# A change to a kernel

A Trainium2 kernel in raw Bass. Each change is traced through the code before it is run; then its result is given, and at the end why.

## The inputs

From the reference program:

~~~python
kernel_name = 'mk_recurrent_d1_jaxref_r4_57a778'
~~~

The reference program's inputs, by name, type and shape:

~~~text
L0_attn_x: float32 [16, 512, 256]
L0_attn_ln0_w: float32 [256]
L0_attn_ln0_b: float32 [256]
L0_attn_ln1_w: float32 [256]
L0_attn_ln1_b: float32 [256]
L0_attn_ln2_w: float32 [256]
L0_attn_ln2_b: float32 [256]
L0_attn_time_decay: float32 [256]
L0_attn_time_first: float32 [256]
L0_attn_tmk: float32 [256]
L0_attn_tmv: float32 [256]
L0_attn_tmr: float32 [256]
L0_attn_Wk: float32 [256, 256]
L0_attn_Wv: float32 [256, 256]
L0_attn_Wr: float32 [256, 256]
L0_attn_Wo: float32 [256, 256]
L0_attn_cmk: float32 [256]
L0_attn_cmr: float32 [256]
L0_attn_Wfk: float32 [1024, 256]
L0_attn_Wfr: float32 [256, 256]
L0_attn_Wfv: float32 [256, 1024]
L0_ffn_Wg: float32 [256, 8]
L0_ffn_W1: float32 [8, 256, 512]
L0_ffn_W2: float32 [8, 512, 256]
~~~

## The kernel

This version passes the check below. Parts that the changes do not touch are left out, as marked.

~~~python
# ... lines 1 to 3 stand in the diff
F32 = mybir.dt.float32
I32 = mybir.dt.int32
F32R = mybir.dt.float32r
ALU = mybir.AluOpType
ACT = mybir.ActivationFunctionType
AX_X = mybir.AxisListType.X
ds = bass.ds
P = 128
ROUTER_ROUNDS = 3
BIT_ROUND = 4
# ... lines 14 to 19 stand in the diff
class Steps:
    def __init__(self, eng, sem, per_run, run, waited):
        self.eng, self.sem, self.per_run, self.run, self.waited = eng, sem, per_run, run, waited
        self.k = 0
    def then(self, ins):
        ins.then_inc(self.sem, 1)
        self.k += 1
        return self.k
    def wait(self, k=None):
        self.eng.wait_ge(self.sem, self.run * self.per_run + (self.k if k is None else k))
        if not isinstance(self.run, int):
            self.eng.sem_inc(self.waited)
    def end(self):
        assert self.k == self.per_run, (self.k, self.per_run)
def rwkv_times_moe(nc, x, xT, vec, ln0_w, ln0_b, WkT, WvT, WrT, WoT, WfkT, WfrT, WfvT, Wg, W1, W2,
                   consts, tile_iota, token_ids, pad_rows, sorted_list, xs_rows, out):
    T, C = x.shape
    SEQ = 512
    NB = T // SEQ
    CH = C // P
    J = SEQ // P
    NTILE = T // P
    HID = WfkT.shape[1]
    HC = HID // P
    E, _, F = W1.shape
    FK = F // P
    CAP = max(1, T // E)
    EPS = 1e-5
    NT = sorted_list.shape[0] // P
    NCH = NTILE // J
    LT = NTILE // (NB - LIST_ROUND)
# ... lines 51 to 56 stand in the diff
            return ctx.enter_context(nc.semaphore(name))
        s_ring = sb("s_ring", [P, 4 * J * C])
        vecs = sb("vecs", [P, CH, len(PARAMS)])
        V = {n: i for i, n in enumerate(PARAMS)}
        wneg = sb("wneg", [P, CH])
        half_w = sb("half_w", [P, CH])
        half_u = sb("half_u", [P, CH])
        w0_bc = sb("w0_bc", [P, C])
        b0_bc = sb("b0_bc", [P, C])
        cst = sb("cst", [P, 5, P])
        ident, esum, eprefix, prefix, ones = (cst[:, i, :] for i in range(5))
        stats0 = sb("stats0", [P, NTILE, 2])
        info = sb("info", [P, NTILE, 4])
        place = sb("place", [P, NTILE], I32)
        expert_at = sb("expert_at", [1, NT], I32)
        stats_cur = sb("stats_cur", [P, J, 2])
        place_cur = sb("place_cur", [P, LT], I32)
        info_cur = sb("info_cur", [P, LT, 4], I32)
        bnst = sb("bnst", [P, J, 6])
        bnst0 = sb("bnst0", [P, J, 6])
        mv0 = sb("mv0", [P, J, 2])
        mv1 = sb("mv1", [P, J, 2])
        mv2 = sb("mv2", [P, J, 2])
        cf1 = sb("cf1", [P, 2, J])
        cf2 = sb("cf2", [P, 2, J])
# ... lines 82 to 91 stand in the diff
            assert at[0] <= ARENA
            return arena[:, at[0] - n:at[0]]
        first_dead = at[0]
        mixA = part(3 * CH * SEQ).rearrange("p (m c t) -> p m c t", m=3, c=CH)
        kvs = part(3 * CH * SEQ).rearrange("p (m c t) -> p m c t", m=3, c=CH)
        E1 = part(CH * SEQ).rearrange("p (c t) -> p c t", c=CH)
        E2 = part(CH * SEQ).rearrange("p (c t) -> p c t", c=CH)
        qb = [part(SEQ) for _ in range(CH)]
        pp = [part(SEQ + 1) for _ in range(CH)]
        lb = [part(SEQ + 1) for _ in range(CH)]
        yy = [part(SEQ + 1) for _ in range(CH)]
        att = part(CH * SEQ).rearrange("p (c t) -> p c t", c=CH)
        dmix = part(CH * SEQ).rearrange("p (c t) -> p c t", c=CH)
# ... lines 105 to 120 stand in the diff
        NE = NTILE * E
        def routing(n=NE):
            nonlocal ra
            ra += n
            assert ra <= DESK
            return desk[:, ra - n:ra]
        logits, probs, work, pexp, selT, oneT, win, mask8 = (routing() for _ in range(8))
        small = routing(8 * NTILE)
        mvA = routing(2 * NTILE)
        wg_sb = routing(CH * E)
        wgc = routing(CH * E)
        erev = routing(E)
        gate = routing(NTILE)
        reset = routing(NE)
        ids_sb = routing(NTILE).bitcast(I32)
        tiny = routing(64)
        iota_sb = routing(NT)
        tw = routing(NT * E)
        w2_sb = desk[:, 0:E * CH * F]
        w1_sb = arena[:, first_dead:first_dead + E * CH * F]
        rc = [first_dead + E * CH * F]
        def ring(n, depth):
            rc[0] += n * depth
            assert rc[0] <= moe_end
            return [arena[:, rc[0] - n * (d + 1):rc[0] - n * d] for d in range(depth)]
        rows = ring(2 * C, RING)
# ... lines 147 to 153 stand in the diff
        row_idx = [sb(f"row_idx{i}", [P, 1], I32) for i in range(RING)]
        s_idx = sb("s_idx", [P, RING], I32)
        out_idx = [sb(f"out_idx{i}", [P, 1], I32) for i in range(RING)]
        info_t = [sb(f"info_t{i}", [P, 4]) for i in range(RING)]
        psT = ctx.enter_context(nc.psum_tensor("psT", [P, 2, 512], F32))
        psM = ctx.enter_context(nc.psum_tensor("psM", [P, 3, 512], F32))
        psKV = ctx.enter_context(nc.psum_tensor("psKV", [P, 2, 512], F32))
        psR = ctx.enter_context(nc.psum_tensor("psR", [P, 512], F32))
# ... lines 162 to 174 stand in the diff
        def tile_row(b):
            return s_ring[:, ds((b & 3) * (J * C), J * C)]
        def wait_run(eng, s, value):
            eng.wait_ge(s, value)
            if not isinstance(value, int):
                eng.sem_inc(S["waited"])
        xT_k = xT.rearrange("(k p) t -> p k t", p=P)
        xrows = x.rearrange("(n p) c -> p n c", p=P)
        xs_store = xs_rows.rearrange("(n p) c -> p n c", p=P)
        y_ps = [psM[:, 2, 0:C], psR[:, 0:C]]
        def steps(eng, step, first=-3):
            for t in range(first, RING):
                step(t, t % RING, t // RING)
            with eng.Fori(1, NT // RING - 1) as g:
                for i in range(RING):
                    step(RING * g + i, i, g)
            for t in range(NT - RING, NT):
                step(t, t % RING, t // RING)
        block = ctx.enter_context(nc.Block())
        @block.sync
        def _(sp):
# ... lines 196 to 199 left out
            def load_channels(n):
                if n >= 2:
                    sp.wait_ge(S["logits_done"], n - 1)
                sp.dma_start(xta[n % 2], xT_k[:, :, n * SEQ:(n + 1) * SEQ]).then_inc(S[f"xta_in{n % 2}"], 16)
            def load_weights(ready, *pairs):
                for w_sb, w_dram in pairs:
                    sp.dma_start(w_sb, w_dram.rearrange("(k p) n -> p k n", p=P)).then_inc(S[ready], 16)
            def load_x(b):
                sp.dma_start(x_in, xrows[:, ds(b * J, J), :]).then_inc(S["x_in"], 16)
            def copy_x(b):
                sp.dma_start(xs_store[:, ds(b * J, J), 0:C], xrows[:, ds(b * J, J), :]).then_inc(S["x_out"], 16)
            def x_free(b):
                wait_run(sp, S["embedded"], b)
            def store_s(b):
                wait_run(sp, S["s_done"], b + 1)
                sp.dma_start(xs_store[:, ds(b * J, J), C:2 * C],
                             tile_row(b).rearrange("p (j c) -> p j c", j=J)).then_inc(S["s_out"], 16)
            load_tokens(0)
            sp.dma_start(x_in, xrows[:, 0:J, :]).then_inc(S["x_in"], 16)
            load_tokens(1)
            sp.dma_start(cst[:], consts[:, 0:5 * P].rearrange("p (i q) -> p i q", i=5)).then_inc(S["ident_in"], 16)
            sp.dma_start(wg_sb.rearrange("p (k e) -> p k e", k=CH),
                         Wg.rearrange("(k p) e -> p k e", p=P)).then_inc(S["wg_in"], 16)
            sp.dma_start(vecs[:], vec.rearrange("(c p) n -> p c n", p=P)).then_inc(S["params_in"], 16)
            sp.dma_start(w0_bc[:], ln0_w.partition_broadcast(P)).then_inc(S["params_in"], 16)
# ... lines 225 to 235 stand in the diff
            sp.dma_start(sorted_list, pad_rows).then_inc(S["pads_out"], 16)
            x_free(1)
            load_x(1)
            for n in (4, 5):
                load_tokens(n)
                load_channels(n)
            for b in range(ROUTER_ROUNDS):
                if b + 2 == 4:
                    store_s(0)
                    sp.wait_ge(S["s_out"], 16)
                x_free(b + 2)
                load_x(b + 2)
# ... lines 248 to 257 left out
            sp.wait_ge(S["routed"], 1)
            for e in range(E):
                sp.dma_start(w2_sb.rearrange("p (e k f) -> p e k f", e=E, k=FK)[:, e],
                             W2[e].rearrange("(k p) f -> p k f", p=P)).then_inc(S["w2_in"], 16)
# ... lines 262 to 264 left out
            sp.wait_ge(S["list_scattered"], 16 * NTILE)
            sp.dma_start(list_sb[:].rearrange("p n w -> p (n w)"),
                         sorted_list.rearrange("(p n) w -> p (n w)", p=P)).then_inc(S["list_in"], 16)
            sp.wait_ge(S["att_done"], CH * NB)
            for e in range(E):
                sp.dma_start(w1_sb.rearrange("p (e k f) -> p e k f", e=E, k=CH)[:, e],
                             W1[e].rearrange("(k p) f -> p k f", p=P)).then_inc(S["w1_in"], 16)
# ... lines 272 to 274 left out
        def _(pool):
# ... lines 276 to 279 left out
            def norm_scales(g, first, last):
                st = Steps(pool, S["pow_ready"], 8, g, S["waited"])
                n = slice(first * J, (last + 1) * J)
                mean, var, half = mv[:, n, 0], mv[:, n, 1], minus_half[:, n]
                scale0, offset0, r, offset = stats0[:, n, 0], stats0[:, n, 1], info[:, n, 2], info[:, n, 3]
# ... lines 285 to 301 left out
                st.then(pool.tensor_tensor(offset, sv[:, 2, n], r, ALU.mult))
                st.end()
            def add_to_list(b, half):
                wait_run(pool, S["list_cur"], b - (LIST_ROUND - 1))
                if isinstance(b, int) and b == LIST_ROUND:
                    pool.wait_ge(S["pads_out"], 16)
                for j in range(half * LT // 2, (half + 1) * LT // 2):
                    pool.indirect_dma_start(sorted_list[:, :], bass.IndirectOffsetOnAxis(place_cur[:, j:j + 1], axis=0),
                                            info_cur[:, j, :], None).then_inc(S["list_scattered"], 16)
            def rstd(b, stats, mv, lnw, cf, step, ready):
                st = Steps(pool, S[step], 2, b, S["waited"])
# ... lines 313 to 324 left out
            def zero_rows():
                pool.wait_ge(S["att_done"], CH * NB)
                for i in range(RING):
                    ins = pool.memset(rows[i], 0.0)
                ins.then_inc(S["rows_zeroed"], 1)
# ... lines 330 to 351 left out
            def gather(t, i, columns=slice(0, 2 * C), source=xs_rows[:, :]):
                wait_run(pool, S["idx_ready"], t + 1)
# ... lines 354 to 356 left out
            def gather_s(t):
                pool.wait_ge(S["s_idx_ready"], 1)
                pool.indirect_dma_start(rows[t][:, C:2 * C], None, xs_rows.rearrange("t (h c) -> (t h) c", h=2),
# ... lines 360 to 366 left out
            pool.wait_ge(S["rows_zeroed"], 1)
            for t in range(RING):
                gather(t, t, slice(0, C), x[:, :])
            pool.wait_ge(S["x_out"], 16 * NB)
            pool.wait_ge(S["s_out"], 16 * NB)
            for t in range(RING):
                gather_s(t)
            with pool.Fori(0, NT // RING - 1) as g:
                for i in range(RING):
                    scatter(RING * g + i, i)
                    gather(RING * g + (RING + i), i)
            for i in range(RING):
                scatter(NT - RING + i, i)
            for i in range(RING):
                pool.wait_ge(S[f"rows_out{i}"], 16 * (NT // RING))
        @block.scalar
        def _(act):
            act.wait_ge(S["params_in"], 48)
            act.activation(wneg[:], vecs[:, :, V["decay"]], ACT.Exp).then_inc(S["decay_exp"], 1)
            def norm0(b):
                wait_run(act, S["fetched"], b + 1)
                wait_run(act, S["x_in"], 16 * b + 16)
                for j in range(J):
                    ins = act.activation(x_in[:, j], x_in[:, j], ACT.Identity,
                                         scale=stats_cur[:, j, 0:1], bias=stats_cur[:, j, 1:2])
                ins.then_inc(S["x0_ready"], 1)
            def norm(b, cf, cf_ready, ready):
                wait_run(act, S[cf_ready], b + 1)
                xs = tile_row(b)
                for j in range(J):
                    ins = act.activation(hn[:, j], xs[:, j * C:(j + 1) * C], ACT.Identity,
                                         scale=cf[:, 0, j:j + 1], bias=cf[:, 1, j:j + 1])
                ins.then_inc(S[ready], 1)
            def affine(b, tr_done, w, bias, ready):
                wait_run(act, S[tr_done], b + 1)
                for c in range(CH):
                    act.activation(hT[:, c, 1:SEQ + 1], psT[:, c, :], ACT.Identity,
# ... lines 404 to 422 left out
            def take_kvr(b, lo, hi):
                if lo == 0 and not (isinstance(b, int) and b == 0):
                    wait_run(act, S["att_done"], 2 * b)
                for u in range(lo, hi):
                    act.wait_ge(S["proj_done"], b * (3 * CH) + (u + 1))
                    dst, src = kvs[:, u // CH, u % CH, :], psM[:, u % 3, :]
                    if u // CH == 2:
                        act.activation(dst, src, ACT.Tanh, scale=0.5).then_inc(S["kvr_ready"], 1)
                    else:
                        act.activation(dst, src, ACT.Copy).then_inc(S["kvr_ready"], 1)
# ... lines 433 to 439 left out
            def logs(b):
                for c in range(CH):
                    wait_run(act, S["state_done"], b * CH + (c + 1))
                    act.activation(lb[c][:, 1:SEQ + 1], lb[c][:, 1:SEQ + 1], ACT.Ln).then_inc(S["log_done"], 1)
# ... lines 444 to 451 left out
            def split_mix(b, c):
                wait_run(act, S["mixk_done"], CH * b + (c + 1))
                act.activation(mix_hi[:, c], kx[:, c], ACT.Copy).then_inc(S["mixk_hi"], 1)
            def relu(b, h):
                if h == 0:
                    wait_run(act, S["tr2_done"], b + 1)
                act.wait_ge(S["kf_done"], b * HC + (h + 1))
                act.activation(kf2[:, h], psM[:, h % 3, :], ACT.Relu).then_inc(S["relu_done"], 1)
            def square(b, h):
                act.wait_ge(S["relu_done"], b * HC + (h + 1))
                act.activation(kf2[:, h], kf2[:, h], ACT.Square).then_inc(S["sq_done"], 1)
            def sigmoid_fr(b):
                if not (isinstance(b, int) and b == 0):
                    wait_run(act, S["s_done"], b)
                for u in range(2):
                    act.wait_ge(S["fr_done"], 2 * b + (u + 1))
                    act.activation(sigf[:, u * 512:(u + 1) * 512], psM[:, (HC + u) % 3, :],
# ... lines 469 to 514 left out
            act.wait_ge(S["weights_in"], 16 * 4)
            act.activation(wfk_hi[:], wfk, ACT.Copy).then_inc(S["wfk_hi_done"], 1)
# ... lines 517 to 529 left out
            round_(NB - 2, further=False)
            round_(NB - 1, ahead=False)
            relus(NB - 1, 0, 1)
            for h in range(2, HC):
                squares(NB - 1, h - 2)
                relus(NB - 1, h)
            sigmoid_fr(NB - 1)
            squares(NB - 1, HC - 2, HC - 1)
            def xn(t, i, g):
                act.wait_ge(S[f"gathered{i}"], g * 16 + 16)
                wait_run(act, S["info_ready"], t + 1)
                if not (isinstance(t, int) and t < 2):
                    wait_run(act, S["turned"], t - 1)
# ... lines 543 to 554 stand in the diff
                wait_run(act, S["y_done"], t + 1)
# ... lines 556 to 568 stand in the diff
                pe.wait_ge(S["wg_in"], 16)
                for k in range(CH):
                    ins = pe.matmul(psR[:, 0:E], ones, wg_sb[:, k * E:(k + 1) * E], start=(k == 0), stop=(k == CH - 1))
                ins.then_inc(S["wg_mean"], 1)
                pe.wait_ge(S["wg_ready"], 1)
            def router(n, q, g):
                pe.wait_ge(S[f"xta_in{q % 2}"], g * 16 + 16)
                if not (isinstance(n, int) and n < 4):
                    wait_run(pe, S["logits_kept"], n - 3)
                for j in range(J):
                    for k in range(CH):
                        ins = pe.matmul(psR[:, (q * J + j) * E:(q * J + j + 1) * E], xta[q % 2][:, k, j * P:(j + 1) * P],
                                        wgc[:, k * E:(k + 1) * E], start=(k == 0), stop=(k == CH - 1))
# ... lines 582 to 587 left out
            def softmax(b, point):
                if point == 1:
# ... lines 590 to 592 left out
                    ins.then_inc(S["probs_turned"], 1)
# ... lines 594 to 609 left out
            def turn(b, ready, done):
                wait_run(pe, S[ready], b + 1)
                for c in range(CH):
                    for j in range(J):
                        ins = pe.transpose(psT[:, c, j * P:(j + 1) * P], hn[:, j, c * P:(c + 1) * P], ident)
# ... lines 615 to 622 left out
            def project(b, *ms):
                for m in ms:
                    w = (wk, wv, wr)[m]
# ... lines 626 to 629 left out
                    for c in range(CH):
# ... lines 631 to 640 left out
                        for k in range(CH):
                            ins = pe.matmul(psM[:, u % 3, :], w[:, k, c * P:(c + 1) * P], mixA[:, m, k, :],
                                            start=(k == 0), stop=(k == CH - 1))
                        ins.then_inc(S["proj_done"], 1)
            def project_out(b):
                wait_run(pe, S["att_done"], CH * b + CH)
                if not (isinstance(b, int) and b == 0):
                    wait_run(pe, S["relu_done"], HC * b)
                    wait_run(pe, S["sigf_done"], 2 * b - 1)
                for j in range(J):
                    for c in range(CH):
                        ins = pe.matmul(psM[:, 1 + j // 2, (j % 2) * C:(j % 2 + 1) * C],
                                        att[:, c, j * P:(j + 1) * P], wo[:, c, :], start=(c == 0), stop=(c == CH - 1))
                ins.then_inc(S["o_done"], 1)
            def hidden(b, extra, rnd):
                wait_run(pe, S["mixk_hi"], CH * b + CH)
                for h in range(HC):
# ... lines 658 to 663 left out
                    else:
                        pe.wait_ge(S["relu_done"], b * HC + (h - 2))
                    n = slice(h * P, (h + 1) * P)
                    for k in range(CH):
                        pe.matmul(psM[:, h % 3, :], wfk_hi[:, k, n], mix_hi[:, k, :],
                                  start=(k == 0), stop=False)
                        pe.matmul(psM[:, h % 3, :], wfk_lo[:, k, n], mix_hi[:, k, :],
# ... lines 671 to 673 left out
                    for k in range(CH):
                        ins = pe.matmul(psM[:, h % 3, :], wfk_hi[:, k, n], mix_lo[:, k, :],
                                        start=False, stop=(k == CH - 1))
                    ins.then_inc(S["kf_done"], 1)
                extra(rnd, 0)
            def receptance(b):
                wait_run(pe, S["mixr2_done"], b + 1)
                for u in range(2):
                    pe.wait_ge(S["relu_done"], b * HC + (HC + u - 2))
                    for j in (2 * u, 2 * u + 1):
                        for k in range(CH):
                            ins = pe.matmul(psM[:, (HC + u) % 3, (j % 2) * C:(j % 2 + 1) * C],
                                            mixB_r[:, k, j * P:(j + 1) * P], wfr[:, k, :],
                                            start=(k == 0), stop=(k == CH - 1))
                    ins.then_inc(S["fr_done"], 1)
            def channel_out(b, j):
                if j == 0:
                    pe.wait_ge(S["sq_done"], b * HC + HC)
                    if not (isinstance(b, int) and b == 0):
                        wait_run(pe, S["s_mult"], b)
                for h in range(HC):
                    ins = pe.matmul(psKV[:, j // 2, (j % 2) * C:(j % 2 + 1) * C], kf2[:, h, j * P:(j + 1) * P],
                                    wfv[:, h, :], start=(h == 0), stop=(h == HC - 1))
# ... lines 697 to 730 left out
            pe.wait_ge(S["proj_w_in"], 48)
# ... lines 732 to 735 left out
                round_(b, router_point)
            round_(ROUTER_ROUNDS, softmax)
            with pe.Fori(BIT_ROUND, SELECT_ROUND) as b:
                round_(b, sum_bit)
            round_(SELECT_ROUND, route)
            with pe.Fori(LIST_ROUND, NB - 1) as b:
                round_(b, nothing)
            round_(NB - 1, nothing, ahead=False)
            hidden(NB - 1, nothing, NB)
            receptance(NB - 1)
            channel_out(NB - 1, 0)
            channel_out(NB - 1, 1)
# ... lines 748 to 761 stand in the diff
                                        xnT[i % 2][:, k, :], start=(k == 0), stop=(k == CH - 1))
                ins.then_inc(S["h_done"], 1)
# ... lines 764 to 775 stand in the diff
                    turn_x(t + 2, (i + 2) % RING)
                if not isinstance(t, int) or t < NT - 1:
                    mlp_in(t + 1, (i + 1) % RING)
                mlp_out(t, i)
            turn_x(0, 0)
# ... lines 781 to 787 stand in the diff
            steps(pe, step, 0)
        @block.vector
        def _(v):
            v.memset(hT[:, :, 0:1], 0.0)
            for c in range(CH):
                v.memset(pp[c][:, 0:1], -1e38)
                v.memset(lb[c][:, 0:1], 0.0)
                ins = v.memset(yy[c][:, 0:1], 0.0)
            ins.then_inc(S["columns_set"], 1)
            v.wait_ge(S["columns_set"], 1)
            def decay_parts():
                v.wait_ge(S["decay_exp"], 1)
                v.tensor_scalar(half_w[:], wneg[:], 0.5, None, ALU.mult)
                v.tensor_scalar(wneg[:], wneg[:], -1.0, None, ALU.mult)
# ... lines 802 to 808 stand in the diff
                v.tensor_tensor(wfk_lo[:], wfk, wfk_hi[:].bitcast(F32), ALU.subtract).then_inc(S["halved"], 1)
                v.wait_ge(S["halved"], 1)
            def router_weights():
                v.wait_ge(S["wg_mean"], 1)
                for k in range(CH):
                    ins = v.scalar_tensor_tensor(wgc[:, k * E:(k + 1) * E], psR[:, 0:E], -1.0 / C,
                                                 wg_sb[:, k * E:(k + 1) * E], ALU.mult, ALU.add)
                ins.then_inc(S["wg_ready"], 1)
            def statistics(b, i, g):
                st = Steps(v, S["a_step"], 2, b, S["waited"])
                wait_run(v, S[f"xa_in{i}"], g * 16 + 16)
                for j in range(J):
# ... lines 821 to 827 left out
                st.then(v.tensor_copy(mvA[:, ds(b * (2 * J), 2 * J)], mv0[:].rearrange("p j s -> p (j s)")))
                st.wait()
                st.end()
            def keep_logits(n, q):
                wait_run(v, S["logits_done"], n + 4)
                v.tensor_copy(logits[:, ds(n * (J * E), J * E)], psR[:, q * J * E:(q + 1) * J * E]
# ... lines 834 to 842 left out
            def scores():
# ... lines 844 to 856 left out
                v.tensor_tensor(te(logits), te(logits), over_e(sm(6)), ALU.subtract).then_inc(S["route_exp_in"], 1)
            def probabilities():
# ... lines 859 to 867 left out
                assert R.k == R_PEXP, R.k
            def turned_probabilities():
                v.wait_ge(S["probs_turned"], 1)
# ... lines 871 to 901 left out
            def count_ties():
# ... lines 903 to 911 left out
                assert R.k == R_COUNTS, R.k
                R.then(v.tensor_tensor_scan(win, ones[:, 0:1].to_broadcast([P, SEQ]), work, 0.0, ALU.mult, ALU.add))
            def select():
# ... lines 915 to 917 left out
                R.then(v.tensor_tensor(tiny[:, 8:9], tiny[:, 7:8], psR[:, 1:2], ALU.subtract))
# ... lines 919 to 922 left out
                assert R.k == R_SEL, R.k
            def choose():
# ... lines 925 to 949 left out
                assert R.k == R_ONEHOT, R.k
            def keep_prefix():
                v.wait_ge(S["route_pe"], 3)
                R.then(v.tensor_copy(win, psR[:]))
                assert R.k == R_KEPT, R.k
            def place_tokens():
# ... lines 956 to 969 left out
                R.then(v.tensor_tensor(c8(4), c8(3), c8(2), ALU.subtract))
                R.wait()
                R.then(v.tensor_scalar(c8(5), c8(4), float(P), -1.0, ALU.mult, ALU.add))
                R.then(v.tensor_tensor(work, work, logits, ALU.subtract))
# ... lines 974 to 991 left out
                R.then(v.scalar_tensor_tensor(place[:], sm(4), float(NT), sm(5), ALU.mult, ALU.add))
                R.then(v.tensor_scalar(info[:, :, 1:2].rearrange("p t o -> p (t o)"), gate, 0.5, None, ALU.mult))
                tw3 = tw[0:1, :].rearrange("p (n e) -> p n e", e=E)
                R.then(v.tensor_tensor(tw3, iota_sb[0:1, :].rearrange("p (n o) -> p n o", o=1).to_broadcast([1, NT, E]),
                                       c8(3)[0:1, :].rearrange("p (o e) -> p o e", o=1).to_broadcast([1, NT, E]), ALU.is_ge))
                R.wait()
                R.then(v.tensor_reduce(win[0:1, 0:NT], tw3, AX_X, ALU.add))
                R.wait()
                R.then(v.tensor_scalar(expert_at[:], win[0:1, 0:NT], float(E - 1), float(CH * F), ALU.min, ALU.mult))
                R.wait()
                v.tensor_copy(tiny[:, 60:61], tiny[:, 0:1]).then_inc(S["routed"], 1)
                R.end()
            def list_part(b):
                n = b - LIST_ROUND
                if not (isinstance(b, int) and b == LIST_ROUND):
                    wait_run(v, S["list_scattered"], n * (16 * LT))
                v.tensor_copy(place_cur[:], place[:, ds(n * LT, LT)])
                v.tensor_copy(info_cur[:].rearrange("p t w -> p (t w)"),
                              info[:].rearrange("p t w -> p (t w)")[:, ds(n * (4 * LT), 4 * LT)].bitcast(I32)
                              ).then_inc(S["list_cur"], 1)
# ... lines 1012 to 1014 left out
            def fetch(b):
                if not (isinstance(b, int) and b == 0):
                    wait_run(v, S["x0_ready"], b)
                v.tensor_copy(stats_cur[:].rearrange("p j s -> p (j s)"),
                              stats0[:].rearrange("p t s -> p (t s)")[:, ds(b * (2 * J), 2 * J)]
                              ).then_inc(S["fetched"], 1)
            def moments(b, mv, st, ready):
                xs = tile_row(b)
                for j in range(J):
                    ins = v.bn_stats(bnst[:, j], xs[:, j * C:(j + 1) * C])
# ... lines 1025 to 1034 left out
            def mix(b, ready, step, outs):
                st = Steps(v, S[step], CH, b, S["waited"])
                for c in range(CH):
                    v.wait_ge(S[ready], CH * b + (c + 1))
                    st.then(v.tensor_tensor(dmix[:, c], hT[:, c, 1:SEQ + 1], hT[:, c, 0:SEQ], ALU.subtract))
                for i, (dst, m, done) in enumerate(outs):
                    for c in range(CH):
                        if i == 0:
                            st.wait(c + 1)
                        ins = v.scalar_tensor_tensor(dst[:, c], dmix[:, c], vecs[:, c, V[m]:V[m] + 1],
                                                     hT[:, c, 0:SEQ], ALU.mult, ALU.add)
# ... lines 1046 to 1055 left out
            def mix2(b):
                mix(b, "h2_ready", "mix2_step", [(kx, "cmk", "mixk_done"), (mixB_r, "cmr", "mixr2_done")])
                for c in range(CH):
                    v.wait_ge(S["mixk_hi"], CH * b + (c + 1))
                    ins = v.tensor_tensor(mix_lo[:, c], kx[:, c], mix_hi[:, c].bitcast(F32), ALU.subtract)
                ins.then_inc(S["mix2_done"], 1)
            def wkv_start(b):
                st = Steps(v, S["wkv_step"], WKV_STEPS, b, S["waited"])
                for c in range(CH):
                    v.wait_ge(S["kvr_ready"], b * (3 * CH) + (c + 1))
                    st.then(v.tensor_tensor_scan(pp[c][:, 1:SEQ + 1], wneg[:, c:c + 1].to_broadcast([P, SEQ]),
                                                 kvs[:, 0, c, :], -1e38, ALU.add, ALU.max))
                for c in range(CH):
                    st.wait(1 + c)
                    st.then(v.tensor_tensor(qb[c], pp[c][:, 0:SEQ], kvs[:, 0, c, :], ALU.subtract))
# ... lines 1071 to 1073 left out
            def wkv_state(b):
                v.wait_ge(S["exp_done"], 2 * b + 2)
                for c in range(CH):
                    v.tensor_tensor_scan(lb[c][:, 1:SEQ + 1], E1[:, c], E2[:, c], 0.0, ALU.mult, ALU.add
                                         ).then_inc(S["state_done"], 1)
            def wkv_gap(b):
                for c in range(CH):
                    wait_run(v, S["log_done"], b * CH + (c + 1))
                    v.tensor_tensor(qb[c], qb[c], lb[c][:, 0:SEQ], ALU.add).then_inc(S["gap_done"], 1)
            def wkv_mix(b):
# ... lines 1084 to 1088 left out
                for c in range(CH):
                    wait_run(v, S["past_done"], b * CH + (c + 1))
                    kept.append(st.then(v.tensor_scalar(pp[c][:, 1:SEQ + 1], E1[:, c], -0.5, 0.5, ALU.mult, ALU.add)))
# ... lines 1092 to 1095 left out
                for c in range(CH):
                    st.wait(fresh[c])
                    means.append(st.then(v.tensor_tensor_scan(yy[c][:, 1:SEQ + 1], pp[c][:, 1:SEQ + 1], E1[:, c],
                                                              0.0, ALU.mult, ALU.add)))
                news = []
                for c in range(CH):
                    st.wait(means[c])
                    news.append(st.then(v.scalar_tensor_tensor(val[:, c], val[:, c], 2.0, yy[c][:, 0:SEQ],
                                                               ALU.mult, ALU.subtract)))
# ... lines 1105 to 1111 left out
                for c in range(CH):
                    st.wait(steps_to[c])
                    sums.append(st.then(v.scalar_tensor_tensor(E2[:, c], yy[c][:, 0:SEQ], 2.0, E2[:, c],
# ... lines 1115 to 1141 left out
            def residual1(b):
# ... lines 1143 to 1145 left out
                v.tensor_tensor(xs, xs, psM[:, 1:3, :].rearrange("p b n -> p (b n)"), ALU.add).then_inc(S["x2_done"], 1)
# ... lines 1147 to 1158 left out
            over_j = lambda a: a[:].rearrange("p (o c) -> p o c", o=1).to_broadcast([P, J, C])
            def embed_scale(b):
# ... lines 1161 to 1163 left out
                v.tensor_tensor(x_in, x_in, over_j(w0_bc), ALU.mult).then_inc(S["scaled0"], 1)
            def embed_shift(b):
                wait_run(v, S["scaled0"], b + 1)
                v.tensor_tensor(tile_row(b).rearrange("p (j c) -> p j c", j=J), x_in, over_j(b0_bc), ALU.add
                                ).then_inc(S["embedded"], 1)
            def index_of(t):
                return list_sb[:, t, 0:1] if isinstance(t, int) else list_sb[:, ds(t, 1), 0:1].rearrange("p n w -> p (n w)")
            def take_index(t, i):
                v.tensor_copy(row_idx[i][:], index_of(t)).then_inc(S["idx_ready"], 1)
            def take_info(t, i):
                src = list_sb[:, t, :] if isinstance(t, int) else list_sb[:, ds(t, 1), :].rearrange("p n w -> p (n w)")
                v.tensor_copy(info_t[i][:], src.bitcast(F32)).then_inc(S["info_ready"], 1)
            def first_indices():
                v.wait_ge(S["list_in"], 16)
                for t in range(RING):
                    take_index(t, t)
                for t in range(3):
                    take_info(t, t)
                v.tensor_scalar(s_idx[:], list_sb[:, 0:RING, 0], 2.0, 1.0, ALU.mult, ALU.add
                                ).then_inc(S["s_idx_ready"], 1)
# ... lines 1184 to 1217 left out
            with v.Fori(BIT_ROUND, SELECT_ROUND) as b:
                round_(b, try_bit)
            round_(SELECT_ROUND, route)
            round_(LIST_ROUND, route)
            with v.Fori(LIST_ROUND + 1, NB - 2) as b:
                round_(b, listing)
            round_(NB - 2, listing, further=False)
            round_(NB - 1, listing, ahead=False, further=False)
            gate_out(NB - 2)
            residual2(NB - 2)
            def mlp_input(t, i):
                src = expert_at[0:1, t:t + 1] if isinstance(t, int) else expert_at[0:1, ds(t, 1)]
# ... lines 1230 to 1239 stand in the diff
                wait_run(v, S["tanh_done"], t + 1)
                if isinstance(t, int) and t < RING:
                    v.wait_ge(S[f"s_gathered{i}"], 16)
                v.tensor_copy(out_idx[i][:], index_of(t))
                st.then(v.scalar_tensor_tensor(out_t[i], y_ps[i % 2], info_t[i][:, 1:2],
                                               rows[i][:, C:2 * C], ALU.mult, ALU.mult))
                st.wait()
                st.then(v.scalar_tensor_tensor(th, th, 1.0, out_t[i], ALU.add, ALU.mult))
                st.wait()
# ... lines 1249 to 1254 stand in the diff
                    wait_run(v, S[f"rows_out{i}"], g * 16)
                combine(t, i, g)
                if not isinstance(t, int) or t < NT - RING:
                    take_index(t + RING, i)
                if not isinstance(t, int) or t < NT - 4:
                    take_info(t + 4, (i + 4) % RING)
# ... lines 1261 to 1270 stand in the diff
    import concourse.bacc as bacc
    from concourse.bass_utils import run_bass_kernel_spmd
    a = {k: np.asarray(v) for k, v in inputs.items()}
    x = np.ascontiguousarray(a["L0_attn_x"]).reshape(-1, a["L0_attn_x"].shape[-1])
    T, C = x.shape
    E = a["L0_ffn_Wg"].shape[1]
    names = dict(ln1_w="ln1_w", ln1_b="ln1_b", ln2_w="ln2_w", ln2_b="ln2_b", decay="time_decay",
                 first="time_first", tmk="tmk", tmv="tmv", tmr="tmr", cmk="cmk", cmr="cmr")
    p = np.arange(P)
    same = p[:, None] % E == p[None, :] % E
    consts = np.concatenate([
        p[:, None] == p[None, :], same, same & (p[:, None] < p[None, :]), p[:, None] <= p[None, :],
        np.ones((P, P)), np.broadcast_to(E - np.arange(E), (P, E))], axis=1).astype(np.float32)
    NT = T // P + E
    arrays = {
# ... lines 1286 to 1295 left out
        "tile_iota": np.arange(NT, dtype=np.float32)[None, :],
        "token_ids": np.arange(T, dtype=np.int32).reshape(T // P, P).T,
        "pad_rows": np.stack([T + np.arange(NT * P), *np.zeros((3, NT * P))], axis=1).astype(np.int32),
# ... lines 1299 to 1301 left out
    args = [nc.dram_tensor(n, v.shape, mybir.dt.from_np(v.dtype), kind="ExternalInput").ap() for n, v in feeds.items()]
    args.append(nc.dram_tensor("sorted_list", (NT * P, 4), I32, kind="Internal").ap())
    args.append(nc.dram_tensor("xs_rows", (T, 2 * C), F32, kind="Internal").ap())
    args.append(nc.dram_tensor("out_0_dram", (T, C), F32, kind="ExternalOutput").ap())
    rwkv_times_moe(nc, *args)
    r = run_bass_kernel_spmd(nc, [feeds], core_ids=[0])
    return r.results[0]["out_0_dram"].reshape(a["L0_attn_x"].shape)
~~~

## The check

Each version is built for the chip and then run in the instruction-level simulator with its race detector on. The run must end, and the outputs must be finite and agree with the reference within bounds. A version can fail by a data race, a semaphore race, a deadlock, NaN or inf, wrong values, a read of memory that it has not written, or a refusal by the build. The simulator fills memory that was never written with NaN and refuses most reads of bytes that still belong to an earlier tile.

## Change 1, to the kernel above

~~~diff
--- before.py
+++ after.py
@@ -1,3 +1,4 @@
+import math
 from contextlib import ExitStack
 import concourse.bass as bass
 from concourse import mybir
@@ -14,6 +15,7 @@
 SELECT_ROUND = BIT_ROUND + 7
 LIST_ROUND = SELECT_ROUND + 1
 RING = 6
+W2_DVE = 4
 R_PEXP, R_COUNTS, R_SEL, R_ONEHOT, R_KEPT, R_ALL = 9, 13, 18, 30, 31, 54
 WKV_STEPS = 16
 PARAMS = ["ln1_w", "ln1_b", "ln2_w", "ln2_b", "decay", "first", "tmk", "tmv", "tmr", "cmk", "cmr"]
@@ -51,6 +53,21 @@
     assert CH == 2 and J == 4 and E * NCH == P and NT >= NTILE + E - 1 and NT % RING == 0
     assert NB == 4 * (ROUTER_ROUNDS + 1) and BIT_ROUND == ROUTER_ROUNDS + 1 and NTILE % LT == 0
     with ExitStack() as ctx:
+        home = {}
+        def planned(name, shape, dt=F32):
+            words = math.prod(shape[1:])
+            home[name] = nc.bump_sbuf(4 * words)[0]
+            return nc.alloc_sbuf_tensor_at(name, shape, dt, offset=home[name])
+        def same_place(name, words, other, first=0):
+            return nc.alloc_sbuf_tensor_at(name, [P, words], F32R, offset=home[other] + 4 * first)
+        ARENA = 28169
+        DESK = 10240
+        arena = planned("arena", [P, ARENA])
+        desk = planned("desk", [P, DESK])
+        wk, wv, wr, wo = (planned(n, [P, CH, C]) for n in ("wk", "wv", "wr", "wo"))
+        mix_hi, mix_lo = (planned(n, [P, CH, SEQ], F32R) for n in ("mix_hi", "mix_lo"))
+        wfk_hi, wfk_lo = (planned(n, [P, CH, HID], F32R) for n in ("wfk_hi", "wfk_lo"))
+        assert home["wfk_lo"] + 4 * CH * HID == home["wk"] + 4 * E * CH * F
         def sb(name, shape, dt=F32):
             return ctx.enter_context(nc.sbuf_tensor(name, shape, dt))
         def sem(name):
@@ -82,10 +99,8 @@
         lnw1 = sb("lnw1", [P, 2, J])
         lnw2 = sb("lnw2", [P, 2, J])
         minus_half = sb("minus_half", [P, NTILE])
-        mix_hi, mix_lo = (sb(n, [P, CH, SEQ], F32R) for n in ("mix_hi", "mix_lo"))
-        wfk_hi, wfk_lo = (sb(n, [P, CH, HID], F32R) for n in ("wfk_hi", "wfk_lo"))
-        ARENA = 30217
-        arena = sb("arena", [P, ARENA])
+        w2_hi = same_place("w2_hi", E * CH * F, "wk")
+        w2_lo = same_place("w2_lo", E * CH * F, "desk")
         at = [0]
         def part(n):
             at[0] += n
@@ -105,16 +120,14 @@
         kx = part(CH * SEQ).rearrange("p (c t) -> p c t", c=CH)
         hT = part(CH * (SEQ + 1)).rearrange("p (c t) -> p c t", c=CH)
         hn = part(J * C).rearrange("p (j c) -> p j c", j=J)
+        x_in = part(J * C).rearrange("p (j c) -> p j c", j=J)
         moe_end = at[0]
-        x_in = part(J * C).rearrange("p (j c) -> p j c", j=J)
         mixB_r = part(CH * SEQ).rearrange("p (c t) -> p c t", c=CH)
         kf2 = part(HC * SEQ).rearrange("p (h t) -> p h t", h=HC)
         sigf = part(J * C)
-        wk, wv, wr, wo, wfr = (part(CH * C).rearrange("p (k n) -> p k n", k=CH) for _ in range(5))
+        wfr = part(CH * C).rearrange("p (k n) -> p k n", k=CH)
         wfk = kf2.rearrange("p h t -> p (h t)")[:, 0:CH * HID].rearrange("p (k n) -> p k n", k=CH)
         wfv = part(HC * C).rearrange("p (k n) -> p k n", k=HC)
-        DESK = 10240
-        desk = sb("desk", [P, DESK])
         xa = [desk[:, i * 1024:(i + 1) * 1024].rearrange("p (j c) -> p j c", j=J) for i in range(2)]
         xta = [desk[:, 2048 + i * 1024:3072 + i * 1024].rearrange("p (k t) -> p k t", k=CH) for i in range(2)]
         ra = 4096
@@ -147,7 +160,11 @@
         xn_t = ring(C, 2)
         xnT = [a.rearrange("p (k t) -> p k t", k=CH) for a in ring(C, 2)]
         w1_t = [a.rearrange("p (k f) -> p k f", k=CH) for a in ring(CH * F, 2)]
-        hT_t = [a.rearrange("p (f t) -> p f t", f=FK) for a in ring(F, 2)]
+        hT_rounded = same_place("hT_rounded", 4 * F, "arena", rc[0])
+        hT_hi = [hT_rounded[:, i * F:(i + 1) * F] for i in (0, 1)]
+        hT_lo = [hT_rounded[:, i * F:(i + 1) * F] for i in (3, 2)]
+        ring(F, 2)
+        hT_t = ring(F, 2)
         th_t = ring(C, 2)
         out_t = ring(C, RING)
         list_sb = sb("list_sb", [P, NT, 4], I32)
@@ -162,13 +179,13 @@
         names = """waited params_in ident_in consts_in xa_in0 xa_in1 xta_in0 xta_in1 weights_in proj_w_in wg_in halved
         a_step a_stats logits_done logits_kept wg_mean wg_ready decay_exp pool_const columns_set
         var_ready pow_ready bit_step bit_counted bit_summed route_step route_pe route_exp_in route_exp_out
-        probs_turned routed pads_out list_cur list_scattered list_in w1_in w2_in
+        probs_turned routed pads_out list_cur list_scattered list_in w1_in w2_in w2_hi_done w2_split
         x_in x_out s_out fetched x0_ready scaled0 embedded moments_step ln1_stats cf1_ready hn1_ready tr1_done
         h1_ready mix1_step mix1_done mixr1_done proj_done kvr_ready wkv_step pre_done relu2_done exp_done att_done o_done
         state_done log_done gap_done past_done now_done
         x2_done ln2_step ln2_stats cf2_ready hn2_ready tr2_done h2_ready mix2_step mixk_done mixk_hi wfk_hi_done mix2_done mixr2_done
         kf_done relu_done sq_done fr_done sigf_done kv_done s_done s_mult rstd1_step rstd2_step
-        rows_zeroed idx_ready s_idx_ready info_ready xn_done turned mlp_in_ready h_done gelu_done y_done tanh_done
+        rows_zeroed idx_ready s_idx_ready info_ready xn_done turned w1_taken xn_taken h_done gelu_done h_hi_done h_lo_done y_done tanh_done
         combine_step combined""".split()
         names += [f"{n}{i}" for n in ("gathered", "s_gathered") for i in range(RING)] + [f"rows_out{i}" for i in range(RING)]
         S = {n: sem(n) for n in names}
@@ -225,11 +242,11 @@
             sp.dma_start(b0_bc[:], ln0_b.partition_broadcast(P)).then_inc(S["params_in"], 16)
             load_channels(0)
             load_channels(1)
-            load_weights("proj_w_in", (wk, WkT), (wv, WvT), (wr, WrT))
+            load_weights("proj_w_in", (wk[:], WkT), (wv[:], WvT), (wr[:], WrT))
             for n in (2, 3):
                 load_tokens(n)
                 load_channels(n)
-            load_weights("weights_in", (wo, WoT), (wfv, WfvT), (wfk, WfkT), (wfr, WfrT))
+            load_weights("weights_in", (wo[:], WoT), (wfv, WfvT), (wfk, WfkT), (wfr, WfrT))
             sp.dma_start(erev, consts[:, 5 * P:5 * P + E]).then_inc(S["consts_in"], 16)
             sp.dma_start(iota_sb[0:1, :], tile_iota).then_inc(S["consts_in"], 16)
             sp.dma_start(ids_sb, token_ids).then_inc(S["consts_in"], 16)
@@ -543,12 +560,21 @@
                 nf = info_t[i]
                 act.activation(xn_t[i % 2], rows[i][:, 0:C], ACT.Identity, scale=nf[:, 2:3], bias=nf[:, 3:4]
                                ).then_inc(S["xn_done"], 1)
+            def take_xn(t, i):
+                wait_run(act, S["turned"], t + 1)
+                if not (isinstance(t, int) and t < 2):
+                    wait_run(act, S["h_done"], t - 1)
+                act.activation(xnT[i % 2].rearrange("p k t -> p (k t)"), psT[:, i % 2, 0:C], ACT.Copy
+                               ).then_inc(S["xn_taken"], 1)
+            def split_w2(e):
+                n = slice(e * CH * F, (e + 1) * CH * F)
+                act.activation(w2_hi[:, n], w2_sb[:, n], ACT.Copy).then_inc(S["w2_hi_done"], 1)
             def gelu(t, i):
                 if not (isinstance(t, int) and t < 2):
                     wait_run(act, S["y_done"], t - 1)
-                act.wait_ge(S["h_done"], t + 1)
-                act.activation(hT_t[i % 2].rearrange("p f t -> p (f t)"), psM[:, i % 2, :], ACT.Gelu
-                               ).then_inc(S["gelu_done"], 1)
+                wait_run(act, S["h_done"], t + 1)
+                act.activation(hT_t[i % 2], psM[:, i % 2, :], ACT.Gelu).then_inc(S["gelu_done"], 1)
+                act.activation(hT_hi[i % 2], psM[:, i % 2, :], ACT.Gelu).then_inc(S["h_hi_done"], 1)
             def tanh(t, i):
                 if not (isinstance(t, int) and t < 2):
                     wait_run(act, S["combined"], t - 1)
@@ -556,13 +582,24 @@
                 act.activation(th_t[i % 2], y_ps[i % 2], ACT.Tanh, scale=info_t[i][:, 1:2]
                                ).then_inc(S["tanh_done"], 1)
             def step(t, i, g):
-                if not isinstance(t, int) or -3 <= t < NT - 3:
+                if not isinstance(t, int) or t < NT - 3:
                     xn(t + 3, (i + 3) % RING, g + (i + 3) // RING)
-                if not isinstance(t, int) or -1 <= t < NT - 1:
+                if not isinstance(t, int) or t < NT - 1:
                     gelu(t + 1, (i + 1) % RING)
-                if not isinstance(t, int) or t >= 0:
-                    tanh(t, i)
-            steps(act, step)
+                if not isinstance(t, int) or t < NT - 2:
+                    take_xn(t + 2, (i + 2) % RING)
+                tanh(t, i)
+            xn(0, 0, 0)
+            xn(1, 1, 0)
+            act.wait_ge(S["w2_in"], 16 * E)
+            act.wait_ge(S["kf_done"], HC * NB)
+            for e in range(W2_DVE, E):
+                split_w2(e)
+            take_xn(0, 0)
+            take_xn(1, 1)
+            xn(2, 2, 0)
+            gelu(0, 0)
+            steps(act, step, 0)
         @block.tensor
         def _(pe):
             def router_weights():
@@ -748,14 +785,15 @@
             def turn_x(t, i):
                 wait_run(pe, S["xn_done"], t + 1)
                 if not (isinstance(t, int) and t < 2):
-                    wait_run(pe, S["mlp_in_ready"], t - 1)
+                    wait_run(pe, S["xn_taken"], t - 1)
                 for k in range(CH):
                     ins = pe.transpose(psT[:, i % 2, k * P:(k + 1) * P], xn_t[i % 2][:, k * P:(k + 1) * P], ident)
                 ins.then_inc(S["turned"], 1)
             def mlp_in(t, i):
-                wait_run(pe, S["mlp_in_ready"], t + 1)
+                wait_run(pe, S["w1_taken"], t + 1)
+                wait_run(pe, S["xn_taken"], t + 1)
                 if not (isinstance(t, int) and t < 2):
-                    wait_run(pe, S["gelu_done"], t - 1)
+                    wait_run(pe, S["h_hi_done"], t - 1)
                 for f in range(FK):
                     for k in range(CH):
                         ins = pe.matmul(psM[:, i % 2, f * P:(f + 1) * P], w1_t[i % 2][:, k, f * P:(f + 1) * P],
@@ -764,12 +802,15 @@
             def mlp_out(t, i):
                 src = expert_at[0:1, t:t + 1] if isinstance(t, int) else expert_at[0:1, ds(t, 1)]
                 w = pe.value_load(src, min_val=0, max_val=(E - 1) * FK * C)
-                wait_run(pe, S["gelu_done"], t + 1)
+                wait_run(pe, S["h_lo_done"], t + 1)
                 if not (isinstance(t, int) and t < 2):
                     wait_run(pe, S["combined"], t - 1)
                 for f in range(FK):
-                    ins = pe.matmul(y_ps[i % 2], hT_t[i % 2][:, f, :], w2_sb[:, ds(w + f * C, C)],
-                                    start=(f == 0), stop=(f == FK - 1))
+                    n = slice(f * P, (f + 1) * P)
+                    pe.matmul(y_ps[i % 2], hT_hi[i % 2][:, n], w2_hi[:, ds(w + f * C, C)], start=(f == 0), stop=False)
+                    pe.matmul(y_ps[i % 2], hT_hi[i % 2][:, n], w2_lo[:, ds(w + f * C, C)], start=False, stop=False)
+                    ins = pe.matmul(y_ps[i % 2], hT_lo[i % 2][:, n], w2_hi[:, ds(w + f * C, C)],
+                                    start=False, stop=(f == FK - 1))
                 ins.then_inc(S["y_done"], 1)
             def step(t, i, g):
                 if not isinstance(t, int) or t < NT - 2:
@@ -781,7 +822,7 @@
             turn_x(1, 1)
             channel_out(NB - 1, 2)
             channel_out(NB - 1, 3)
-            pe.wait_ge(S["w2_in"], 16 * E)
+            pe.wait_ge(S["w2_split"], 1)
             pe.wait_ge(S["relu_done"], HC * NB)
             pe.wait_ge(S["sigf_done"], 2 * NB)
             mlp_in(0, 0)
@@ -802,7 +843,7 @@
                 v.tensor_scalar(half_u[:], vecs[:, :, V["first"]], 0.5, None, ALU.mult)
             def prepare():
                 v.wait_ge(S["weights_in"], 16 * 4)
-                v.tensor_scalar(wo.rearrange("p k n -> p (k n)"), wo.rearrange("p k n -> p (k n)"), 0.125, None, ALU.mult)
+                v.tensor_scalar(wo[:].rearrange("p k n -> p (k n)"), wo[:].rearrange("p k n -> p (k n)"), 0.125, None, ALU.mult)
                 v.tensor_scalar(wfv.rearrange("p k n -> p (k n)"), wfv.rearrange("p k n -> p (k n)"), 0.5, None,
                                 ALU.mult)
                 v.wait_ge(S["wfk_hi_done"], 1)
@@ -1230,10 +1271,22 @@
                 w = v.value_load(src, min_val=0, max_val=(E - 1) * CH * F)
                 if not (isinstance(t, int) and t < 2):
                     wait_run(v, S["h_done"], t - 1)
-                v.tensor_copy(w1_t[i % 2].rearrange("p k f -> p (k f)"), w1_sb[:, ds(w, CH * F)])
-                v.wait_ge(S["turned"], t + 1)
-                v.tensor_copy(xnT[i % 2].rearrange("p k t -> p (k t)"), psT[:, i % 2, 0:C]
-                              ).then_inc(S["mlp_in_ready"], 1)
+                v.tensor_copy(w1_t[i % 2].rearrange("p k f -> p (k f)"), w1_sb[:, ds(w, CH * F)]
+                              ).then_inc(S["w1_taken"], 1)
+            def split_h(t, i):
+                wait_run(v, S["h_hi_done"], t + 1)
+                v.tensor_tensor(hT_lo[i % 2], hT_t[i % 2], hT_hi[i % 2].bitcast(F32), ALU.subtract
+                                ).then_inc(S["h_lo_done"], 1)
+            def split_w2():
+                v.wait_ge(S["w2_in"], 16 * E)
+                v.wait_ge(S["kf_done"], HC * NB)
+                whole = slice(0, W2_DVE * CH * F)
+                v.tensor_copy(w2_hi[:, whole], w2_sb[:, whole]).then_inc(S["w2_hi_done"], 1)
+                for e in range(E):
+                    n = slice(e * CH * F, (e + 1) * CH * F)
+                    v.wait_ge(S["w2_hi_done"], E - W2_DVE + 1) if e >= W2_DVE else v.wait_ge(S["w2_hi_done"], 1)
+                    ins = v.tensor_tensor(w2_lo[:, n], w2_sb[:, n], w2_hi[:, n].bitcast(F32), ALU.subtract)
+                ins.then_inc(S["w2_split"], 1)
             def combine(t, i, g):
                 st = Steps(v, S["combine_step"], 2, t, S["waited"])
                 th = th_t[i % 2]
@@ -1249,6 +1302,8 @@
                 v.tensor_tensor(out_t[i], th, rows[i][:, 0:C], ALU.add).then_inc(S["combined"], 1)
                 st.end()
             def step(t, i, g):
+                if not isinstance(t, int) or t < NT - 1:
+                    split_h(t + 1, (i + 1) % RING)
                 if not isinstance(t, int) or t < NT - 3:
                     mlp_input(t + 3, (i + 3) % RING)
                 if not (isinstance(t, int) and t < RING):
@@ -1261,10 +1316,12 @@
             v.wait_ge(S["w1_in"], 16 * E)
             mlp_input(0, 0)
             mlp_input(1, 1)
+            split_w2()
             gate_out(NB - 1)
             residual2(NB - 1)
+            take_info(3, 3)
+            split_h(0, 0)
             mlp_input(2, 2)
-            take_info(3, 3)
             steps(v, step, 0)
 def kernel(**inputs):
     import numpy as np
~~~

### Trace

1. Hunks in diff order.
- `import math`, `W2_DVE = 4`.
- `planned`/`same_place`: arena, desk, wk..wo, mix_hi/lo, wfk_hi/lo get recorded addresses; ARENA 30217 to 28169.
- `w2_hi` laid over wk onward, `w2_lo` over desk (F32R).
- `x_in` now before `moe_end`; wk..wo out of the arena.
- `hT_rounded` (4F) over the next arena words, `hT_hi`, `hT_lo`, two more F slots.
- Semaphores: `w2_hi_done w2_split w1_taken xn_taken h_hi_done h_lo_done`; `mlp_in_ready` gone.
- `wk[:]` spellings in DMAs and in `prepare`.
- ACT: `take_xn`, its `split_w2`, a second Gelu, new prologue.
- PE: waits renamed, `mlp_out` becomes three matmuls per f, wait on `w2_split`.
- DVE: `mlp_input` loses the xnT copy; `split_h`, `split_w2` added, prologue reordered.

2. Constants. `NB == 4 * (ROUTER_ROUNDS + 1)` gives NB = 16, T = 8192, NTILE = 64, NCH = 16, and `E * NCH == P` gives E = 8. CH = 2, C = 256. A psM bank of 512 filled by FK blocks of P gives F = 512, FK = 4. E·CH·F = 8192 words. The address assert needs 4·512 + 2·1024 + 2·CH·HID = 8192, so HID = 1024 and HC = 8, consistent with `wfk` as a slice of kf2.

3. Space. The arena drops 2048 words, exactly the four 512-word weights moved out. The MoE rings grow by 2F = 1024 words, exactly the J·C = 1024 of `x_in` now below `moe_end`. No net growth apart from possible padding; no sum is needed.

4. Does `w2_hi` overwrite live weights? Writers wait `kf_done` ≥ HC·NB = 128, which the last `hidden(15)` supplies after its reads of mix_hi, mix_lo, wfk_hi and wfk_lo. The projections and `project_out` precede on the PE, whose matmuls complete in order as the Trainium skill's TensorE page states. That closes the overlay.

5. hT slots. `ring(F,2)` takes slots 0 and 1, the second takes 2 and 3, and `ring` returns the highest first, so `hT_t[0]` is slot 3 and `hT_t[1]` slot 2. `hT_lo` uses (3, 2): in-place subtraction with matching index. `hT_hi` uses (0, 1), disjoint. `gelu(2)` rewrites slots 3 and 0 after `wait_run(act, S["y_done"], 1)`, after `mlp_out(0)`. `split_h(t)` waits `h_hi_done` t+1, carried by the later of two ACT instructions in a strict FIFO queue. Closed.

6. Pipeline order and deadlock. ACT: xn(0), xn(1), splits for e = 4..7, take_xn(0), take_xn(1), xn(2), gelu(0). PE: turn_x(0), turn_x(1), the remaining channel_out, then `w2_split`, then mlp_in(0). DVE: mlp_input(0), mlp_input(1), split_w2, gate_out, residual2, take_info(3), split_h(0), mlp_input(2). Past `xn(0)` and `xn(1)`, ACT's splits need only `w2_in` and `kf_done`, so DVE's wait for five counts is served, `w2_split` rises, mlp_in(0) runs with w1_taken 1 and xn_taken 1, and gelu(0) gets h_done 1. Step 0: turn_x(2) needs xn_done 3 (xn(2) precedes gelu(0)) and xn_taken 1; mlp_in(1) needs xn_taken 2; mlp_out(0) needs h_lo_done 1. ACT's xn(3) needs info_ready 4, given by `take_info(3, 3)`. A middle trip t: mlp_in(t+1) needs w1_taken t+2, issued at DVE step t-2. The last trip omits t+1, t+2 and t+3 by its guards. No cycle appears in the printed lines; the middle of `first_indices`' caller is left out.

7. psT and psM. `turn_x(t)` waits xn_taken t-1 before rewriting bank t % 2; `take_xn(t)` waits h_done t-1 before rewriting xnT. `mlp_in(t)` waits `h_hi_done` t-1, later than both Gelu reads of its psM bank. `y_ps` uses psM bank 2 and psR, guarded by `combined`. Closed.

8. Operands. F32R stationary and moving tensors are both F32R in all three matmuls of `mlp_out`; `start` is only on f = 0's first and `stop` on f = 3's last. DVE's `bitcast(F32)` reads follow the printed pattern of wfk_hi. Nothing is refused here.

9. In-place `w2_lo`. `w2_lo` lies on the same bytes as `w2_sb`. DVE overwrites experts 4..7, which ACT reads in its split. The wait for e ≥ 4 is `E - W2_DVE + 1` = 5, the total of every increment: 1 from DVE plus 4 from ACT. Five can only be reached when all have finished, so that part closes.

10. Experts 0..3. DVE runs `v.tensor_copy(w2_hi[:, whole], w2_sb[:, whole]).then_inc(S["w2_hi_done"], 1)` over 4096 words, then `v.wait_ge(S["w2_hi_done"], 1)`, then reads `w2_hi[:, n]` for e = 0. Can something other than the DVE copy bring the count to 1? ACT runs, for e in 4..7, `act.activation(w2_hi[:, n], ...).then_inc(S["w2_hi_done"], 1)` on the same semaphore. Both engines are released by the same two conditions, `w2_in` 128 and `kf_done` 128, and nothing orders ACT's first increment after DVE's copy. So the wait for 1 can be met by ACT with DVE's copy still running.

11. How likely? ACT's first piece is 1024 elements: about 186 + 0.833·1024, near 1040 ns. DVE's copy is 4096 fp32 elements at two per cycle, near 2.1 µs plus overhead. If both start together, ACT counts first. If DVE is late from its `w1_in` wait, ACT has counted even earlier. The ambiguity is present on any schedule.

12. Does DVE's own order save the read? The Trainium skill's VectorE page says the drain does not make a same-engine read-after-write safe without a semaphore. The `wait_ge` 1 was the ordering, and it does not identify DVE's increment. The subtraction for expert 0 then lacks order after the copy, and its in-place write of w2_sb equally lacks order after the copy's read. A data race is thus the consequence of the ambiguous wait.

13. Weighing. Layout, ring aliasing, pipeline and PSUM waits close. The one fault is `w2_hi_done`, raised by two unordered engines while DVE waits for an intermediate value of 1. The semaphore ambiguity is the cause and stands on every schedule; the unordered access to `w2_hi` follows from it. The forecast is a semaphore race, with a data race report as the nearest alternative.

Verdict before the run: it fails with a semaphore race (chance of passing: 5 in 100).

### Result

The version failed with a semaphore race.

~~~text
SemaphoreRace: Activation (I-1723) increments semaphore 138:w2_hi_done from 1 to 2 and is not ordered after DVE (I-6721)'s wait for it >= 1, which can be met by DVE (I-6719) (incremented it to 1) and also by this update: on hardware the wait may pass after either.
~~~

## Trying a fix

Step 10 found this fault: I-1723 is one of ACT's `split_w2(e)` pieces raising `w2_hi_done` from 1 to 2, I-6719 is DVE's 4096-word copy, and I-6721 carries the wait for 1. DVE's copy needs a count that ACT cannot raise; `w2_split`, raised by DVE alone, supplies it.

~~~diff
--- before.py
+++ after.py
@@ -823,5 +823,5 @@
             channel_out(NB - 1, 2)
             channel_out(NB - 1, 3)
-            pe.wait_ge(S["w2_split"], 1)
+            pe.wait_ge(S["w2_split"], 2)
             pe.wait_ge(S["relu_done"], HC * NB)
             pe.wait_ge(S["sigf_done"], 2 * NB)
@@ -1282,8 +1282,8 @@
                 v.wait_ge(S["kf_done"], HC * NB)
                 whole = slice(0, W2_DVE * CH * F)
-                v.tensor_copy(w2_hi[:, whole], w2_sb[:, whole]).then_inc(S["w2_hi_done"], 1)
+                v.tensor_copy(w2_hi[:, whole], w2_sb[:, whole]).then_inc(S["w2_split"], 1)
                 for e in range(E):
                     n = slice(e * CH * F, (e + 1) * CH * F)
-                    v.wait_ge(S["w2_hi_done"], E - W2_DVE + 1) if e >= W2_DVE else v.wait_ge(S["w2_hi_done"], 1)
+                    v.wait_ge(S["w2_hi_done"], E - W2_DVE) if e >= W2_DVE else v.wait_ge(S["w2_split"], 1)
                     ins = v.tensor_tensor(w2_lo[:, n], w2_sb[:, n], w2_hi[:, n].bitcast(F32), ALU.subtract)
                 ins.then_inc(S["w2_split"], 1)
~~~

`w2_hi_done` now rises only from ACT's four pieces, and DVE waits for all 4. `w2_split` reaches 1 with DVE's copy and 2 with the last subtraction, which follows DVE's wait for 1; the PE waits for 2. ACT's writes reach the PE's order through DVE's wait for 4. No semaphore or space is added. The remaining risk is a fault that the first one hid, in the new MLP pipeline or the overlays; the printed waits show none. Chance of passing: 85 in 100.

The patched version passed the check.

The run confirms the patch on the simulator; it was not run on a chip. It cures the fault. `w2_split` is raised by DVE alone, `w2_hi_done` by ACT alone, and the PE's wait for 2 comes after both halves. It gives up no overlap: experts 4 to 7 waited for all four ACT pieces before it too.

## Why change 1 failed

A wait for at least a count tolerates a further increment that can meet it in place of a counted one only if that is ordered after the wait, or after the increments that the wait counted. ACT's were ordered after neither. Before the change the W2 weights were not split: `mlp_out` read `w2_sb` itself behind the PE's wait on `w2_in`.

On a chip, too, the wait may pass after either increment, as the message says, and the VectorE page of the Trainium skill says DVE's drain does not make a same-engine read-after-write safe without a semaphore. If ACT counts first, nothing rules out a stale read of `w2_hi`. One stale read measured there is of the tail of the previous write, while expert 0's subtraction reads the first quarter of the copy; whether it would read stale data was not run.

The trace in hindsight. The forecast was right. Step 10 decided it, by asking which increments can bring `w2_hi_done` to 1. Its sentence "Both engines are released by the same two conditions" is incomplete: before its pieces ACT also runs `xn(0, 0, 0)` and `xn(1, 1, 0)`, which wait for `gathered0`, `gathered1` and `info_ready`, and DVE first waits for `w1_in`. None of these orders ACT's first increment after DVE's copy, so the conclusion stands. Step 11's conclusion, "The ambiguity is present on any schedule", is true, but its timing is one-sided: it weighs only cases in which ACT counts first, and in the reported run DVE raised the count to 1 and ACT made it 2. Step 9 holds: 5 is the total of all increments. Step 6 leaned in part on left-out lines. The result settles the ambiguity; the patched version's run found no fault in the overlays, the ring slots or the pipeline order, which it shares.

To carry over. When several producers raise one semaphore, check each wait below the full total: if an increment that it does not count can meet it in place of one that it counts, and is ordered neither after the wait nor after the increments that it counts, such a wait does not say whose part has finished.
